# A change to a kernel

A Trainium2 kernel in Tile for eight cores. Each change is traced through the code before it is run; then its result is given, and at the end why.

## The inputs

From the reference program:

~~~python
kernel_name = 'mk_adj_preln_d2_adj_r2_31dd20'
~~~

The reference program's inputs, by name, type and shape, before any split over the cores:

~~~text
x: bfloat16 [5120, 64]
adj: bfloat16 [5120, 5120]
L0_gnn_W_u: bfloat16 [64, 64]
L0_gnn_diag_u: bfloat16 [2048]
L0_gnn_par_u: bfloat16 [2]
L0_gnn_W_i: bfloat16 [64, 64]
L0_gnn_diag_i: bfloat16 [3072]
L0_gnn_par_i: bfloat16 [2]
L0_gnn_ln_gamma: bfloat16 [64]
L0_gnn_ln_beta: bfloat16 [64]
L1_gnn_weight: bfloat16 [4, 64, 64]
L1_gnn_bias: bfloat16 [64]
~~~

## The kernel

This version passes the check below.

~~~python
from concourse import bass, mybir
from concourse.masks import make_identity
F32 = mybir.dt.float32
BF16 = mybir.dt.bfloat16
AF = mybir.ActivationFunctionType
ALU = mybir.AluOpType
ET = mybir.EngineType
EPS = 1e-5
GROUPS = [list(range(8))]
ROWS8 = ("core_a", "core_b", "hbm")
def input_shard_spec():
    return {"adj": (ROWS8, None), "x": (ROWS8, None)}
def kernel(tc, ins, outs):
    nc = tc.nc
    adj, x, out = ins["adj"], ins["x"], outs[0]
    with (
        tc.sbuf_pool(name="sb", bufs=1) as sb,
        tc.sbuf_pool(name="wk", bufs=3) as wk,
        tc.psum_pool(name="ps", bufs=1) as ps,
    ):
        def bank(k, shape, dt=F32):
            return ps.tile(shape, dt, name=f"bank{k}", tag=f"b{k}")
        trecv = [sb.tile([128, 8, 64], BF16, name=f"trecv{q}") for q in range(5)]
        tfull = [sb.tile([128, 8, 64], BF16, name=f"tfull{q}") for q in range(5)]
        zf = [[sb.tile([128, 8, 64], BF16, name=f"zf{s}_{i}") for i in range(5)] for s in range(3)]
        of = [sb.tile([32, 8, 4, 64], BF16, name=f"of{r}") for r in range(5)]
        shared = [t[:] for t in trecv + tfull + zf[0] + zf[1] + zf[2] + of]
        idb = sb.tile([128, 128], BF16, name="idb")
        x_sb = sb.tile([128, 5, 64], BF16, name="x_sb")
        wui = sb.tile([128, 64], BF16, name="wui")
        dcat = sb.tile([40, 128], BF16, name="dcat")
        par = sb.tile([128, 2, 2], BF16, name="par")
        gam = sb.tile([128, 64], BF16, name="gam")
        bet = sb.tile([128, 64], BF16, name="bet")
        bia = sb.tile([128, 64], BF16, name="bia")
        wl = sb.tile([64, 4, 64], BF16, name="wl")
        w1 = ins["L1_gnn_weight"]
        nat = [[sb.tile([128, 1024], BF16, name=f"nat{q}_{i}")[:] for i in range(5)] for q in range(5)]
        loads = []
        def load(q, i):
            dma = nc.sync.dma_start(out=nat[q][i], in_=adj[i * 128:(i + 1) * 128, q * 1024:(q + 1) * 1024])
            if len(loads) >= 3:
                info = mybir.DependencyInfo(mybir.DependencyClass.Sync, mybir.DependencyReason.DATA)
                tc.add_manual_dep(dma.ins, loads[max(len(loads) - 4, 0)].ins.name, info, reason="short queue of loads")
            loads.append(dma)
        with tc.manual_schedule(engines={ET.SP, ET.Activation, ET.DVE, ET.Pool}):
            nc.vector.memset(idb[:], 0.0)
            warm = sb.tile([128, 512], BF16, name="warm")
            nc.vector.memset(warm[:], 0.0)
            eps = sb.tile([128, 1], F32, name="eps")
            nc.vector.memset(eps[:], EPS)
            kind = sb.tile([128, 40], BF16, name="kind")
            nc.vector.memset(kind[:], 0.0)
            nc.vector.memset(kind[0:64, 0:16], 1.0)
            nc.vector.memset(kind[64:128, 16:40], 1.0)
            user = sb.tile([128, 40], F32, name="user")
            nc.vector.memset(user[:, 0:16], 1.0)
            nc.vector.memset(user[:, 16:40], 0.0)
            cv = nc.vector.partition_id()
            early = sb.tile([128, 1], BF16, name="early")
            nc.vector.tensor_copy(out=early[:], in_=warm[:, bass.ds(cv, 1)])
            make_identity(nc, idb[:], nomemset=True)
            nc.gpsimd.dma_start(out=wui[0:64, :], in_=ins["L0_gnn_W_u"][:, :])
            nc.gpsimd.dma_start(out=wui[64:128, :], in_=ins["L0_gnn_W_i"][:, :])
            nc.gpsimd.dma_start(out=dcat[16:40, :], in_=ins["L0_gnn_diag_i"][:].rearrange("(m p) -> m p", p=128))
            root = sb.tile([128, 1], F32, name="root")
            nc.scalar.activation(root[:], eps[:], AF.Sqrt)
            nc.sync.dma_start(out=x_sb[:], in_=x[:, :].rearrange("(i p) f -> p i f", p=128))
            load(0, 0)
            load(0, 1)
            nc.sync.dma_start(out=par[:, 0, :], in_=ins["L0_gnn_par_u"][:].partition_broadcast(128))
            nc.sync.dma_start(out=par[:, 1, :], in_=ins["L0_gnn_par_i"][:].partition_broadcast(128))
            load(0, 2)
            nc.sync.dma_start(out=dcat[0:16, :], in_=ins["L0_gnn_diag_u"][:].rearrange("(m p) -> m p", p=128))
            load(0, 3)
            load(0, 4)
            for q in range(1, 5):
                for i in range(5):
                    load(q, i)
            nc.sync.dma_start(out=bet[:], in_=ins["L0_gnn_ln_beta"][:].partition_broadcast(128))
            nc.sync.dma_start(out=gam[:], in_=ins["L0_gnn_ln_gamma"][:].partition_broadcast(128))
            nc.sync.dma_start(out=bia[:], in_=ins["L1_gnn_bias"][:].partition_broadcast(128))
        with (
            tc.collective(replica_groups=GROUPS, shared_outs=shared, sems=21) as cc,
            tc.manual_schedule(engines={ET.PE, ET.DVE, ET.Activation, ET.Pool}),
        ):
            sems = iter(cc.sems)
            def sender(dsts):
                s, left, total = next(sems), list(dsts), [0]
                def send(dst, src, **pat):
                    total[0] += cc.remote_dma_broadcast_einops(dst, src, remote_sem=s, **pat)
                    left.pop()
                    if not left:
                        cc.wait_inc(s, total[0], acquire=list(dsts))
                return send
            def senders(tiles, *sizes):
                out, k = [], 0
                for n in sizes:
                    out += [sender([t[:] for t in tiles[k:k + n]])] * n
                    k += n
                return out
            send_t = senders(trecv, 1, 1, 2, 1)
            send_f = senders(tfull, 1, 1, 2, 1)
            send_z = [senders(zf[0], 1, 1, 1, 1, 1), senders(zf[1], 1, 2, 2), senders(zf[2], 3, 2)]
            send_o = senders(of, 2, 2, 1)
            AG = dict(repeat="R p f -> S p R f")
            wp = bank(7, [128, 512])
            for _ in range(6):
                nc.tensor.matmul(wp[:], lhsT=warm[:, 0:128], rhs=warm[:], start=True, stop=True)
            at = {}
            ntr = [0]
            class Transposes:
                def __init__(self, k, to=None):
                    self.q, self.r = k // 5, k % 5
                    self.pt = bank(2 + ntr[0] % 3 if to is None else to, [128, 8, 128], BF16)
                    ntr[0] += 1
                def part(self, ds):
                    for d in ds:
                        nc.tensor.transpose(self.pt[:, d, :], nat[self.q][self.r][:, d * 128:(d + 1) * 128], idb[:])
                def copy(self, eng):
                    dst = at[self.q, self.r] = sb.tile([128, 8, 128], BF16, name=f"at{self.q}_{self.r}")
                    if eng == "a":
                        nc.scalar.copy(
                            out=dst[:].rearrange("p d n -> p (d n)").bitcast(F32),
                            in_=self.pt[:].rearrange("p d n -> p (d n)").bitcast(F32),
                        )
                    else:
                        nc.vector.tensor_copy(out=dst[:], in_=self.pt[:])
            def transposes(k, eng, evacuate=True, to=None):
                tr = Transposes(k, to)
                tr.part(range(8))
                if not evacuate:
                    return lambda: tr.copy(eng)
                tr.copy(eng)
            mv = sb.tile([128, 5, 2], F32, name="mv0")
            st = sb.tile([128, 5, 6], F32, name="st0")
            xr = [sb.tile([128, 2, 64], BF16, name=f"xr{i}") for i in range(5)]
            rs = sb.tile([128, 5], F32, name="rs0")
            cf = sb.tile([128, 2], F32, name="cf")
            cfd = sb.tile([128, 1], F32, name="cfd")
            cfr = sb.tile([128, 5], F32, name="cfr")
            sc = sb.tile([128, 5], F32, name="sc")
            hbs = [sb.tile([128, 64], BF16, name=f"hb{i}") for i in range(5)]
            et = [sb.tile([128, 64], BF16, name=f"e{i}") for i in range(5)]
            e = [t[:] for t in et]
            TILES = (range(0, 2), range(2, 5))
            hT = [sb.tile([128, len(g), 128], BF16, name=f"hT{k}") for k, g in enumerate(TILES)]
            hTp = [bank(5 + k, [128, len(g), 128], BF16) for k, g in enumerate(TILES)]
            hwp = {}
            def e_center(k):
                for i in TILES[k]:
                    nc.vector.bn_stats(st[:, i, :], x_sb[:, i, :])
                for i in TILES[k]:
                    nc.vector.bn_aggr(mv[:, i, :], st[:, i, :])
                for i in TILES[k]:
                    nc.vector.tensor_scalar(
                        out=xr[i][:], in0=x_sb[:, i, :].unsqueeze(1).to_broadcast([128, 2, 64]), scalar1=mv[:, i, 0:1], scalar2=0.0,
                        op0=ALU.subtract, op1=ALU.max,
                    )
            def e_transpose(k):
                for j, i in enumerate(TILES[k]):
                    nc.tensor.transpose(hTp[k][:, j, :], xr[i][:].rearrange("p a f -> p (a f)"), idb[:])
            def e_evacuate(k):
                nc.scalar.copy(out=hT[k][:].bitcast(F32), in_=hTp[k][:].bitcast(F32))
            def e_weight(k):
                hwp[k] = bank(7 - 2 * k, [128, len(TILES[k]), 64])
                for j, i in enumerate(TILES[k]):
                    nc.tensor.matmul(hwp[k][:, j, :], lhsT=hT[k][:, j, :], rhs=wk5[:, i, :], start=True, stop=True)
            def e_add(k):
                for j, i in enumerate(TILES[k]):
                    nc.vector.scalar_tensor_tensor(
                        out=e[i], in0=hwp[k][:, j, :], scalar=sc[:, i:i + 1], in1=hbs[i][:],
                        op0=ALU.mult, op1=ALU.add,
                    )
            wk5 = sb.tile([128, 5, 64], BF16, name="wk5")
            dT = bank(1, [128, 40], BF16)
            tb, tps = {}, {}
            def tpart(k):
                q, r = k // 5, k % 5
                if r == 0:
                    tps[q] = bank(q % 2, [128, 8, 64])
                for d in range(8):
                    nc.tensor.matmul(
                        tps[q][:, d, :], lhsT=nat[q][r][:, d * 128:(d + 1) * 128], rhs=e[r],
                        start=(r == 0 and d == 0), stop=(r == 4), skip_group_check=True,
                    )
                if r == 4:
                    tb[q] = sb.tile([128, 8, 64], BF16, name=f"tb{q}")
                    nc.scalar.copy(out=tb[q][:], in_=tps[q][:])
            e_center(0)
            copy0 = transposes(0, "a", evacuate=False)
            e_transpose(0)
            e_center(1)
            nc.scalar.activation(rs[:], mv[:, :, 1], AF.Sqrt, bias=eps[:], scale=1.0)
            e_evacuate(0)
            copy0()
            copy1 = transposes(1, "a", evacuate=False)
            e_transpose(1)
            e_evacuate(1)
            copy1()
            nc.vector.reciprocal(rs[:], rs[:])
            for i in range(5):
                nc.gpsimd.tensor_tensor(
                    out=hbs[i][:], in0=xr[i][:, 0, :], in1=rs[:, i:i + 1].to_broadcast([128, 64]), op=ALU.mult
                )
            nc.vector.tensor_tensor(out=cf[:], in0=par[:, :, 0], in1=par[:, :, 1], op=ALU.mult)
            nc.vector.tensor_tensor(out=cfd[:], in0=cf[:, 0:1], in1=cf[:, 1:2], op=ALU.subtract)
            nc.vector.tensor_scalar(
                out=cfr[:], in0=user[:, bass.ds(cv * 5, 5)], scalar1=cfd[:], scalar2=cf[:, 1:2], op0=ALU.mult, op1=ALU.add
            )
            for k, g in enumerate(TILES):
                n, to = len(g), slice(g[0], g[-1] + 1)
                nc.vector.tensor_tensor(
                    out=wk5[:, to, :], in0=wui[:].unsqueeze(1).to_broadcast([128, n, 64]),
                    in1=kind[:, bass.ds(cv * 5 + g[0], n)].unsqueeze(2).to_broadcast([128, n, 64]), op=ALU.mult,
                )
                if k == 0:
                    nc.vector.tensor_tensor(out=cfr[:], in0=cfr[:], in1=rs[:], op=ALU.mult)
            nc.tensor.transpose(dT[:], dcat[:], idb[0:40, 0:40])
            nc.vector.tensor_tensor(out=sc[:], in0=dT[:, bass.ds(cv * 5, 5)], in1=cfr[:], op=ALU.mult)
            e_weight(0)
            transposes(2, "a")
            e_weight(1)
            e_add(0)
            e_add(1)
            tpart(0)
            tpart(1)
            transposes(3, "a")
            tpart(2)
            tpart(3)
            base = sb.tile([128, 5, 64], F32, name="base")
            gamn = sb.tile([128, 64], F32, name="gamn")
            mb = sb.tile([128, 5], F32, name="mb")
            wst = sb.tile([128, 4, 64], BF16, name="wst")
            nc.vector.memset(wst[64:128, :, :], 0.0)
            w0s = [sb.tile([128, 128], BF16, name=f"w0_{r}") for r in range(5)]
            for r in range(5):
                nc.vector.memset(w0s[r][:, 64:128], 0.0)
            def norm_constants():
                nc.vector.scalar_tensor_tensor(
                    out=base[:], in0=base[:], scalar=-1.0, in1=bet[:].unsqueeze(1).to_broadcast([128, 5, 64]),
                    op0=ALU.mult, op1=ALU.subtract,
                )
                nc.scalar.activation(gamn[:], gam[:], AF.Copy, scale=-1.0)
                nc.vector.tensor_reduce(out=mb[:], in_=base[:], op=ALU.add, axis=mybir.AxisListType.X)
                nc.vector.tensor_scalar(out=mb[:], in0=mb[:], scalar1=1.0 / 64, scalar2=None, op0=ALU.mult)
                for r in range(5):
                    nc.gpsimd.tensor_tensor(
                        out=base[:, r, :], in0=base[:, r, :], in1=mb[:, r:r + 1].to_broadcast([128, 64]), op=ALU.subtract
                    )
            def cheb_constants():
                nc.scalar.activation(wst[0:64, 0, :], wl[:, 3, :], AF.Copy, scale=-4.0)
                nc.scalar.activation(wst[0:64, 1, :], wl[:, 2, :], AF.Copy, scale=-2.0)
                nc.vector.scalar_tensor_tensor(
                    out=wst[0:64, 2, :], in0=wl[:, 3, :], scalar=3.0, in1=wl[:, 1, :], op0=ALU.mult, op1=ALU.subtract
                )
                nc.vector.tensor_tensor(out=wst[0:64, 3, :], in0=wl[:, 2, :], in1=wl[:, 0, :], op=ALU.subtract)
            def tsend(q):
                send_t[q](trecv[q][:], tb[q][:], rearrange="R p S f -> S p R f")
            tms = [sb.tile([128, 64], BF16, name=f"tm{q}") for q in range(5)]
            def tfsend(q):
                send_f[q](tfull[q][:], tms[q][:], **AG)
            def tsum(q):
                with nc.allow_low_precision("sum in fp32, result used as bf16"):
                    op = nc.vector.tensor_reduce(
                        out=tms[q][:], in_=trecv[q][:].rearrange("p s f -> p f s"), op=ALU.add,
                        axis=mybir.AxisListType.X,
                    )
                tfsend(q)
                return op
            HB = [5, 6, 2, 3, 4]
            hps = {}
            def hcell(q, r, ds=range(8)):
                if r not in hps:
                    hps[r] = bank(HB[r], [128, 64])
                for d in ds:
                    nc.tensor.matmul(
                        hps[r][:], lhsT=at[q, r][:, d, :], rhs=tfull[q][:, d, :],
                        start=(q == 0 and d == 0), stop=(q == 4 and d == 7),
                    )
            transposes(4, "a")
            tpart(4)
            for i in range(5):
                nc.gpsimd.tensor_tensor(out=base[:, i, :], in0=x_sb[:, i, :], in1=hbs[i][:], op=ALU.add)
            for k in range(5, 20):
                tpart(k)
                transposes(k, "av"[k % 2])
            late = sb.tile([128, 1], BF16, name="late")
            tpart(20)
            transposes(20, "a")
            tpart(21)
            nc.gpsimd.tensor_copy(out=late[:], in_=nat[4][1][:, 0:1])
            for q in range(4):
                tsend(q)
            tsum(0)
            tpart(22)
            transposes(21, "a")
            tpart(23)
            tr22 = Transposes(22)
            tr22.part(range(0, 4))
            tpart(24)
            tsend(4)
            after_sum = tsum(1)
            dma = nc.sync.dma_start(out=wl[:], in_=w1.rearrange("k i o -> i k o"))
            info = mybir.DependencyInfo(mybir.DependencyClass.Sync, mybir.DependencyReason.DATA)
            tc.add_manual_dep(dma.ins, after_sum.ins.name, info, reason="the exchange of t goes first")
            tr22.part(range(4, 8))
            tr22.copy("a")
            transposes(23, "a")
            tsum(2)
            transposes(24, "a", to=1)
            tsum(3)
            hcell(0, 0)
            hcell(0, 1)
            tsum(4)
            norm_constants()
            cheb_constants()
            for q, r in ((0, 2), (0, 3), (1, 0), (0, 4), (1, 1), (2, 0), (3, 0)):
                hcell(q, r)
            x1n = [sb.tile([128, 64], F32, name=f"x1n_{r}") for r in range(5)]
            s1s = [sb.tile([128, 64], F32, name=f"s1_{r}") for r in range(5)]
            wT = [sb.tile([128, 128], BF16, name=f"wT{r}") for r in range(5)]
            ps3 = [sb.tile([128, 64], BF16, name=f"p3_{r}") for r in range(5)]
            gs = [sb.tile([128, 3, 64], F32, name=f"g{r}") for r in range(5)]
            xb = [sb.tile([128, 64], F32, name=f"xb{r}") for r in range(5)]
            sth = [sb.tile([128, 6], F32, name=f"sth{r}") for r in range(5)]
            mvh = [sb.tile([128, 2], F32, name=f"mvh{r}") for r in range(5)]
            rs_h = [sb.tile([128, 1], F32, name=f"rsh{r}") for r in range(5)]
            us = [sb.tile([128, 1], F32, name=f"us{r}") for r in range(5)]
            mean_x = [sb.tile([128, 1], F32, name=f"mx{r}") for r in range(5)]
            sq = [sb.tile([128, 64], F32, name=f"sq{r}") for r in range(5)]
            vx = [sb.tile([128, 1], F32, name=f"vx{r}") for r in range(5)]
            rs_x = [sb.tile([128, 1], F32, name=f"rsx{r}") for r in range(5)]
            def h_stats(r):
                nc.vector.bn_stats(sth[r][:], hps[r][:])
            def h_aggr(r):
                nc.vector.bn_aggr(mvh[r][:], sth[r][:])
            def h_sqrt(r):
                nc.scalar.activation(rs_h[r][:], mvh[r][:, 1:2], AF.Sqrt, bias=eps[:], scale=1.0)
            def h_recip(r):
                nc.vector.reciprocal(rs_h[r][:], rs_h[r][:])
            def scaled_h(r):
                nc.vector.scalar_tensor_tensor(
                    out=s1s[r][:], in0=hps[r][:], scalar=mvh[r][:, 0:1], in1=gamn[:], op0=ALU.subtract, op1=ALU.mult,
                    accum_out=us[r][:],
                )
            def minus_x1(r):
                nc.vector.scalar_tensor_tensor(
                    out=x1n[r][:], in0=s1s[r][:], scalar=rs_h[r][:], in1=base[:, r, :], op0=ALU.mult, op1=ALU.add
                )
            def x_mean(r):
                nc.vector.scalar_tensor_tensor(
                    out=mean_x[r][:], in0=us[r][:], scalar=1.0 / 64, in1=rs_h[r][:], op0=ALU.mult, op1=ALU.mult
                )
            def second_relu(r):
                nc.vector.tensor_scalar(
                    out=w0s[r][:, 0:64], in0=x1n[r][:], scalar1=mean_x[r][:], scalar2=0.0, op0=ALU.subtract, op1=ALU.min
                )
            def x_square(r):
                nc.scalar.activation(
                    sq[r][:], x1n[r][:], AF.Square, bias=mean_x[r][:], scale=-1.0, accum_out=vx[r][:]
                )
            def x_sqrt(r):
                nc.scalar.activation(rs_x[r][:], vx[r][:], AF.Sqrt, bias=eps[:], scale=1.0 / 64)
            def x_recip(r):
                nc.vector.reciprocal(rs_x[r][:], rs_x[r][:])
            def w_transpose(r):
                pt = bank(7, [128, 128], BF16)
                nc.tensor.transpose(pt[:], w0s[r][:], idb[:])
                nc.scalar.copy(out=wT[r][:].bitcast(F32), in_=pt[:].bitcast(F32))
            def w_weight(r):
                if r % 2 == 0:
                    pws[r] = pws[r + 1] = bank((0, 1, 7)[r // 2], [128, 2, 4, 64])
                pw = pws[r][:, r % 2, :, :]
                nc.tensor.matmul(
                    pw.rearrange("p k o -> p (k o)"), lhsT=wT[r][:], rhs=wst[:].rearrange("p k o -> p (k o)"),
                    start=True, stop=True, skip_group_check=True,
                )
                nc.scalar.activation(ps3[r][:], pw[:, 0, :], AF.Copy, scale=rs_x[r][:])
                send_z[0][r](zf[0][r][:], ps3[r][:], **AG)
            pws = {}
            def w_rest(r):
                nc.scalar.activation(gs[r][:], pws[r][:, r % 2, 1:4, :], AF.Copy, scale=rs_x[r][:])
            def rest(r):
                nc.vector.scalar_tensor_tensor(
                    out=xb[r][:], in0=gs[r][:, 2, :], scalar=mb[:, r:r + 1], in1=x1n[r][:], op0=ALU.subtract, op1=ALU.subtract
                )
                nc.vector.tensor_tensor(out=xb[r][:], in0=xb[r][:], in1=bia[:], op=ALU.add)
            def hcells(r, qs):
                for q in qs:
                    hcell(q, r)
            hcell(4, 0)
            h_stats(0)
            h_aggr(0)
            h_sqrt(0)
            scaled_h(0)
            h_recip(0)
            minus_x1(0)
            x_mean(0)
            hcells(1, range(2, 5))
            h_stats(1)
            second_relu(0)
            x_square(0)
            h_aggr(1)
            h_sqrt(1)
            scaled_h(1)
            hcells(2, range(1, 5))
            hcell(1, 3)
            x_sqrt(0)
            w_transpose(0)
            h_stats(2)
            h_recip(1)
            h_aggr(2)
            x_recip(0)
            h_sqrt(2)
            minus_x1(1)
            x_mean(1)
            hcell(2, 3)
            hcell(3, 3)
            w_weight(0)
            x_square(1)
            x_sqrt(1)
            scaled_h(2)
            second_relu(1)
            h_recip(2)
            minus_x1(2)
            x_mean(2)
            hcell(4, 3)
            hcell(1, 4)
            hcell(2, 4, range(0, 4))
            w_transpose(1)
            h_stats(3)
            x_recip(1)
            second_relu(2)
            h_aggr(3)
            x_square(2)
            hcell(2, 4, range(4, 8))
            hcell(3, 4)
            hcell(4, 4, range(0, 4))
            w_weight(1)
            h_sqrt(3)
            scaled_h(3)
            hcell(4, 4, range(4, 8))
            h_stats(4)
            h_aggr(4)
            h_recip(3)
            scaled_h(4)
            minus_x1(3)
            x_mean(3)
            w_transpose(2)
            x_sqrt(2)
            h_sqrt(4)
            x_recip(2)
            second_relu(3)
            h_recip(4)
            x_square(3)
            def block_of(i, c):
                m = 5 * c + i
                return m // 8, m % 8
            BANKS = [[5, 6, 2, 3, 4], [0, 1, 7, 5, 6], [2, 3, 4, 0, 1]]
            acc = [[None] * 5 for _ in range(3)]
            def cell(s, r, i, first, last):
                for k in range(8):
                    q, d = block_of(i, k)
                    nc.tensor.matmul(
                        acc[s][r][:], lhsT=at[q, r][:, d, :], rhs=zf[s][i][:, k, :],
                        start=(first and k == 0), stop=(last and k == 7),
                    )
            def done(s, r):
                if s < 2:
                    v = wk.tile([128, 64], BF16, name="v", tag="v")
                    nc.vector.tensor_tensor(out=v[:], in0=acc[s][r][:], in1=gs[r][:, s, :], op=ALU.add)
                    send_z[s + 1][r](zf[s + 1][r][:], v[:], **AG)
                    return
                o = wk.tile([128, 64], BF16, name="o", tag="o")
                nc.vector.tensor_tensor(out=o[:], in0=acc[2][r][:], in1=xb[r][:], op=ALU.add)
                send_o[r](of[r][:], o[:], repeat="R (p a) f -> S p R a f", sizes={"a": 4})
                for k in {1: (0, 1), 3: (2, 3), 4: (4,)}.get(r, ()):
                    nc.sync.dma_start(
                        out=out[:, :].rearrange("(c i p a) f -> i p c (a f)", i=5, p=32, a=4)[k],
                        in_=of[k][:].rearrange("p c a f -> p c (a f)"),
                    )
            ORDERS = (
                [(r, 0) for r in range(5)] + [(r, 1) for r in range(4)] + [(r, 2) for r in range(3)] + [(4, 1)]
                + [(r, 3) for r in range(3)] + [(3, 2)] + [(r, 4) for r in range(3)] + [(3, 3), (3, 4), (4, 2), (4, 3), (4, 4)],
                [(r, i) for i in range(5) for r in range(3)] + [(r, i) for r in range(3, 5) for i in range(5)],
                [(r, i) for i in range(3) for r in range(3)] + [(r, i) for r in range(3) for i in (3, 4)]
                + [(r, i) for r in range(3, 5) for i in range(5)],
            )
            beside = {
                (0, 3): lambda: (w_weight(2), minus_x1(4), x_mean(4), second_relu(4), x_sqrt(3)),
                (0, 6): lambda: (w_transpose(3), x_square(4), x_sqrt(4), x_recip(3)),
                (0, 8): lambda: (w_weight(3), x_recip(4)),
                (0, 9): lambda: w_transpose(4),
                (0, 11): lambda: (w_weight(4), [w_rest(r) for r in range(5)]),
                (1, 6): lambda: [rest(r) for r in range(5)],
            }
            for s, order in enumerate(ORDERS):
                seen = {}
                for n, (r, i) in enumerate(order):
                    if (s, n) in beside:
                        beside[s, n]()
                    if acc[s][r] is None:
                        acc[s][r] = bank(BANKS[s][r], [128, 64])
                    seen[r] = seen.get(r, 0) + 1
                    cell(s, r, i, seen[r] == 1, seen[r] == 5)
                    if seen[r] == 5:
                        done(s, r)
~~~

## The check

Each version is built for the chip and then run in the instruction-level simulator with its race detector on. The run must end, and the outputs must be finite and agree with the reference within bounds. A version can fail by a data race, a semaphore race, a deadlock, NaN or inf, wrong values, a read of memory that it has not written, or a refusal by the build. The simulator fills memory that was never written with NaN and refuses most reads of bytes that still belong to an earlier tile. Tile gives a tile its slot at its first write; tiles of one tag take their slots in the order in which the code first writes them, while other ready work may be reordered; a deadlock over slots is found when the kernel is built.

## Change 1, to the kernel above

~~~diff
--- before.py
+++ after.py
@@ -445,15 +445,14 @@
             h_aggr(4)
             h_recip(3)
             scaled_h(4)
+            w_transpose(2)
+            x_sqrt(2)
+            x_recip(2)
             minus_x1(3)
             x_mean(3)
-            w_transpose(2)
-            x_sqrt(2)
             h_sqrt(4)
-            x_recip(2)
             second_relu(3)
             h_recip(4)
-            x_square(3)
             def block_of(i, c):
                 m = 5 * c + i
                 return m // 8, m % 8
@@ -488,7 +487,7 @@
                 + [(r, i) for r in range(3, 5) for i in range(5)],
             )
             beside = {
-                (0, 3): lambda: (w_weight(2), minus_x1(4), x_mean(4), second_relu(4), x_sqrt(3)),
+                (0, 3): lambda: (w_weight(2), x_square(3), minus_x1(4), x_mean(4), second_relu(4), x_sqrt(3)),
                 (0, 6): lambda: (w_transpose(3), x_square(4), x_sqrt(4), x_recip(3)),
                 (0, 8): lambda: (w_weight(3), x_recip(4)),
                 (0, 9): lambda: w_transpose(4),
~~~

### Trace

1. Hunk 1 moves `w_transpose(2)` and `x_sqrt(2)` to directly after `scaled_h(4)`, and `x_recip(2)` with them, ahead of `minus_x1(3)` and `x_mean(3)`. It deletes `x_square(3)` after `h_recip(4)`. Hunk 2 inserts `x_square(3)` in the `(0, 3)` lambda between `w_weight(2)` and `minus_x1(4)`. Touched: tag b7 through `pt`, `wT[2]`, `vx[2]`, `rs_x[2]`, `sq[3]`, `vx[3]`. No shape, tag, pool or semaphore count changes.

2. Does `w_transpose(2)` still read written data? It reads `w0s[2]`. Columns 0:64 come from `second_relu(2)`, issued before `x_square(2)`; columns 64:128 come from the memset loop over `w0s`. Both are ahead of the new position. The PE queue between the old and new place held nothing: `minus_x1(3)` and `x_mean(3)` are DVE instructions. So PE order is exactly as before.

3. Is the bank 7 order altered? Late first writes to b7 run `pt` for r=0, 1, 2, then 3 at (0,6), 4 at (0,9), then `pws[4]` at (0,11), then `acc[1][2]`. The sequence is the same. The `pt` for r=2 needs `pt` for r=1 released, which is the ACT copy into `wT[1]`, traced before `x_square(2)`. That copy waits on nothing moved here.

4. The ACT order near the change is now: `ps3[1]` copy, `h_sqrt(3)`, `wT[2]` copy, `x_sqrt(2)`, `h_sqrt(4)`, then in the lambda `ps3[2]`, `x_square(3)`, `x_sqrt(3)`. `x_sqrt(2)` reads `vx[2]`, written by `x_square(2)` further up. `h_sqrt(4)` reads `mvh[4]`, from `h_aggr(4)`, which sits on DVE ahead of `x_recip(2)`. The relevant ACT inputs are therefore ahead of the new DVE wait.

5. The DVE order is now `h_aggr(4)`, `h_recip(3)`, `scaled_h(4)`, `x_recip(2)`, `minus_x1(3)`, `x_mean(3)`, `second_relu(3)`, `h_recip(4)`. Can `x_recip(2)` stall for ever? It waits for ACT `x_sqrt(2)`, which follows the `wT[2]` copy, which waits for the PE transpose, which waits for `second_relu(2)` and the earlier hcells on PE. ACT also passes `h_sqrt(3)`, fed by `h_aggr(3)`, and `ps3[1]`, fed by `w_weight(1)` and `x_recip(1)`. All of those DVE producers come earlier than `x_recip(2)`. None needs `minus_x1(3)` or anything after it, so there is no cycle; the cost is a later `minus_x1(3)`.

6. Does any reader of `vx[3]` now precede its writer? The sole reader is `x_sqrt(3)`, last in the `(0, 3)` tuple, and Python evaluates the tuple left to right, so `x_square(3)` is traced first. Its inputs `x1n[3]` and `mean_x[3]` come from `minus_x1(3)` and `x_mean(3)` before the loop. `x_recip(3)` follows at (0,6), and `w_weight(3)` reads `rs_x[3]` at (0,8).

7. `x_square(3)` and `x_sqrt(3)` are now neighbours on ACT. The Trainium skill's VectorE page warns of a ScalarE accumulator output read stale by the next op's `scale` operand when no semaphore stands between. Here `vx[3]` is a tracked tile written through `accum_out=vx[r][:]` and read as `in_`; Tile tracks that RAW and emits the wait. The moved pair also has DVE `x_recip(2)` crossing engines on `rs_x[2]`, another tracked dependency.

8. Could the late `x_square(3)` deadlock across cores? It stands behind ACT `ps3[2]`, which waits for `w_weight(2)` on PE, behind cells (0,0), (1,0), (2,0). Those read `zf[0][0]`, sent by `w_weight(0)` on every core, long before. They write banks 5, 6, 2, last held by `hps[0]`, `hps[1]`, `hps[2]`; the readers `scaled_h(0..2)` are earlier on DVE. `ps3[2]` needs `rs_x[2]`, also earlier. Nothing in that chain needs `vx[3]`. The next cells, (3,0), (4,0), (0,1), do not need it either; `zf[0][3]` is first consumed at n=15, after `w_weight(3)` at n=8.

9. After the lambda, DVE runs `minus_x1(4)`, `x_mean(4)`, `second_relu(4)`, reading tile 4 data only, and `hps[3]`, `hps[4]` were already released by `scaled_h(3)` and `scaled_h(4)`. Hence `acc[0][3]` and `acc[0][4]` in banks 3 and 4 get slots. The arithmetic operands are untouched, and send order, r=0 to 4, is the same, so the semaphore totals stand.

10. Weighing: no fault found. The riskiest new placement is `x_square(3)` directly before its reader `x_sqrt(3)`, closed by their order in the `(0, 3)` tuple together with the tracked `vx[3]` dependency; second is `x_recip(2)` blocking DVE, closed by every feeding instruction being earlier. The forecast is that the version passes.

Verdict before the run: it passes the check (chance of passing: 96 in 100).

### Result

The version passed the check.

## Why change 1 passed

A near version read memory that it had not written, or went out of bounds:

~~~text
concourse.bass_interp.WorkerFailure: Worker process crashed during simulation: 1 (exit code 1), 2 (exit code 1), 3 (exit code 1), 4 (exit code 1), 5 (exit code 1), 6 (exit code 1), 7 (exit code 1), 8 (exit code 1)
Worker 1 raised RuntimeError: Attempt to read data for sbuf tensor rsx2_1013 (id: 213) accessed memory that's uninitialized
(The other workers' errors are in this exception's `raised`, and on stderr.)
~~~

From that version to this one:

~~~diff
--- before.py
+++ after.py
@@ -446,9 +446,9 @@
             h_recip(3)
             scaled_h(4)
+            w_transpose(2)
+            x_sqrt(2)
             x_recip(2)
             minus_x1(3)
             x_mean(3)
-            w_transpose(2)
-            x_sqrt(2)
             h_sqrt(4)
             second_relu(3)
~~~

The easiest break is the moved pair on `rs_x[2]`. `x_recip(2)` is `nc.vector.reciprocal(rs_x[r][:], rs_x[r][:])`: it reads the tile in place. Its only other writer is `x_sqrt(2)`, which writes `rs_x[r][:]` from `vx[r][:]`. In this version `x_sqrt(2)` is traced immediately before `x_recip(2)`, so the reciprocal has a tracked write to wait for across ScalarE and VectorE.

The near version keeps `x_recip(2)` straight after `scaled_h(4)` while `w_transpose(2)` and `x_sqrt(2)` come only after `x_mean(3)`. Its message names the tile `rsx2_1013`, uninitialized: the name prefix of `rs_x[2]`. A later-traced write gives no read-after-write dependency to an earlier read, so nothing held the reciprocal.

No wait cycle arises either: `x_sqrt(2)` reads `vx[2]` from `x_square(2)`, which is issued earlier, and the ScalarE work ahead of it needs nothing from `minus_x1(3)` onward. The other move is safe because the `(0, 3)` tuple evaluates `x_square(3)` before `x_sqrt(3)`, the reader of `vx[3]`.

The deciding rule, that a read is bound to writes traced before it, rests on the code order, Tile's dependency tracking and the message.

On a chip. No chip run of this version is shown, and a pass in the simulator leaves that open.

The trace in hindsight. The forecast was right. Steps 4 and 5 carry it: they set out the new orders and say `x_recip(2)` "waits for ACT `x_sqrt(2)`", though without stating that this holds only because `x_sqrt(2)` is traced first. Step 10 ranks `x_square(3)` as the riskiest placement; the near version broke at `x_recip(2)`.

Step 8 is false in "first consumed at n=15": five cells `(r, 0)`, four `(r, 1)` and three `(r, 2)` fill n=0 to 11, `(4, 1)` is n=12, so `(0, 3)` is n=13. Its conclusion stands, since `w_weight(3)` is at n=8. Step 9's "After the lambda" is also inexact: `minus_x1(4)`, `x_mean(4)` and `second_relu(4)` are issued inside the `(0, 3)` lambda; nothing in its conclusion turns on that.

The pass settles the deadlock doubts of steps 5 and 8 for the simulator only.

To carry over. When a square root on one engine and an in-place reciprocal of its result on another are moved in the code, check that the line writing the tile is still traced before the line that reads and overwrites it, since Tile can only wait for a write already traced.
